# A change to a kernel

A Trainium2 kernel in Tile for eight cores. Each change is traced through the code before it is run; then its result is given, and at the end why.

## The inputs

From the reference program:

~~~python
kernel_name = 'mk_prb_d1_jaxref_r8_b42707'
_drawn_inputs = setup_float32
def setup_float32(seed: int=0):
    np.random.seed(seed)
    _w = jnp.asarray
    def _L0_attn_setup():
        import jax, jax.numpy as jnp
        import numpy as np
        B, T, D, R = (4, 256, 128, 32)
        key = jax.random.key(0)
        kx, ku = jax.random.split(key)
        x = jax.random.normal(kx, (B, T, D), dtype=jnp.float32)
        U = jax.random.normal(ku, (D, R), dtype=jnp.float32) * 0.05
        return {'x': x, 'U': U}
    _L0_attn_in = _L0_attn_setup()
    def _L0_ffn_setup():
        import jax, jax.numpy as jnp
        import numpy as np
        B, S, H = (4, 256, 128)
        E, K = (8, 2)
        I_R, I_S = (4 * H, 8 * H)
        CAP_FACTOR = 1.25
        SCALE = 1.0
        key = jax.random.key(0)
        ks = jax.random.split(key, 9)
        std = 0.02
        return {'x': jax.random.normal(ks[0], (B, S, H), jnp.float32), 'router_w': std * jax.random.normal(ks[1], (E, H), jnp.float32), 'rg': std * jax.random.normal(ks[2], (E, H, I_R), jnp.float32), 'ru': std * jax.random.normal(ks[3], (E, H, I_R), jnp.float32), 'rd': std * jax.random.normal(ks[4], (E, I_R, H), jnp.float32), 'sg': std * jax.random.normal(ks[5], (H, I_S), jnp.float32), 'su': std * jax.random.normal(ks[6], (H, I_S), jnp.float32), 'sd': std * jax.random.normal(ks[7], (I_S, H), jnp.float32)}
    _L0_ffn_in = _L0_ffn_setup()
    _d = {'L0_attn_x': _L0_attn_in['x'], 'L0_attn_U': _L0_attn_in['U'], 'L0_ffn_router_w': _L0_ffn_in['router_w'], 'L0_ffn_rg': _L0_ffn_in['rg'], 'L0_ffn_ru': _L0_ffn_in['ru'], 'L0_ffn_rd': _L0_ffn_in['rd'], 'L0_ffn_sg': _L0_ffn_in['sg'], 'L0_ffn_su': _L0_ffn_in['su'], 'L0_ffn_sd': _L0_ffn_in['sd']}
    _x0 = _d['L0_attn_x']
    _d['L0_attn_x'] = jax.random.normal(jax.random.fold_in(jax.random.key(0), 1), (4, 512, 128), dtype=_x0.dtype)
    del _x0
    return _d
def setup_float32(seed=0):
    import zlib
    import numpy as np
    out = dict(_drawn_inputs(seed))
    spreads = {}
    factors = {'L0_attn_U': 8.0,
     'L0_ffn_router_w': 8.0,
     'L0_ffn_rg': 8.0,
     'L0_ffn_ru': 8.0,
     'L0_ffn_rd': 8.0,
     'L0_ffn_sg': 6.802,
     'L0_ffn_su': 6.762,
     'L0_ffn_sd': 6.765}
    for name, (base, spread) in spreads.items():
        noise = np.random.default_rng([zlib.crc32(name.encode()), seed]).standard_normal(out[name].shape)
        drawn = base * np.exp(spread * noise) if base else spread * noise
        out[name] = jnp.asarray(drawn.astype(out[name].dtype))
    for name, factor in factors.items():
        out[name] = (out[name] * factor).astype(out[name].dtype)
    return out
def setup_inputs():
    return {k: jnp.asarray(v).astype(jnp.bfloat16) for k, v in setup_float32(0).items()}
~~~

## The kernel

This version passes the check below.

~~~python
import concourse.bass as bass
from concourse import mybir
A = mybir.AluOpType
F = mybir.ActivationFunctionType
AX = mybir.AxisListType
BF = mybir.dt.bfloat16
FH = mybir.dt.float16
FP = mybir.dt.float32
ENG = mybir.EngineType
CAP = 320
CHUNKS = [(0, 128), (128, 128), (256, 64)]
BIG = 512.0
OFFMAX = 400.0
LN_EPS = 1e-5
RMS_EPS = 1.1920928955078125e-07
NR = 130
def input_shard_spec():
    return {
        "L0_attn_x": (("core_a", "core_b"), "hbm", None),
        "L0_ffn_rg": (("core_a", "core_b", "hbm"), None, None),
        "L0_ffn_ru": (("core_a", "core_b", "hbm"), None, None),
        "L0_ffn_rd": (("core_a", "core_b", "hbm"), None, None),
    }
def kernel(tc, ins, outs):
    nc = tc.nc
    with (
        tc.sbuf_pool(name="sb", bufs=1) as sb,
        tc.psum_pool(name="ps", bufs=1) as ps,
        tc.manual_schedule(engines={ENG.PE, ENG.Activation, ENG.DVE, ENG.Pool, ENG.SP}),
    ):
        body(tc, nc, sb, ps, ins, outs)
def body(tc, nc, sb, ps, ins, outs):
    V, G, T, SC = nc.vector, nc.gpsimd, nc.tensor, nc.scalar
    x_d = ins["L0_attn_x"][:, :, :].rearrange("a t h -> (a t) h")
    out_d = outs[0][:, :, :].flatten_outer_dims().rearrange("(r p i) h -> p r (i h)", r=8, i=2)
    def S(shape, dtype, name):
        return sb.tile(shape, dtype, name=name)
    def P(shape, dtype, name, tag, bufs):
        return ps.tile(shape, dtype, name=name, tag=tag, bufs=bufs)
    x = S([128, 2, 128], BF, "x")
    nc.sync.dma_start(out=x[:], in_=x_d.rearrange("(i p) h -> p i h", i=2))
    SC.preload_act_table(F.Silu)
    rw = S([8, 128], BF, "rw")
    SC.dma_start(out=rw[:], in_=ins["L0_ffn_router_w"][:, :])
    sg = S([128, 1024], BF, "sg")
    nc.sync.dma_start(out=sg[:], in_=ins["L0_ffn_sg"][:, :])
    su = S([128, 1024], BF, "su")
    nc.sync.dma_start(out=su[:], in_=ins["L0_ffn_su"][:, :])
    u = S([128, 128], BF, "u")
    nc.sync.dma_start(out=u[:, 0:32], in_=ins["L0_attn_U"][:, :])
    rga = S([128, 512], BF, "rga")
    rgb = S([128, 512], BF, "rgb")
    rua = S([128, 512], BF, "rua")
    rub = S([128, 512], BF, "rub")
    for ta, tb, name in ((rga, rgb, "L0_ffn_rg"), (rua, rub, "L0_ffn_ru")):
        src = ins[name][:, :, :].rearrange("e h i -> h (e i)")
        nc.sync.dma_start(out=ta[1:128, :], in_=src[0:127, :])
        nc.sync.dma_start(out=ta[0:1, :], in_=src[127:128, :])
        nc.sync.dma_start(out=tb[:], in_=src[127:128, :].to_broadcast([128, 512]))
    rd = S([128, 4, 128], BF, "rd")
    nc.sync.dma_start(out=rd[:], in_=ins["L0_ffn_rd"][:, :, :].rearrange("e (p k) h -> p (e k) h", k=4))
    sd = S([128, 8, 128], BF, "sd")
    nc.sync.dma_start(out=sd[:], in_=ins["L0_ffn_sd"][:, :].rearrange("(p k) h -> p k h", k=8))
    xr = S([128, 2, 128], BF, "xr")
    nc.sync.dma_start(out=xr[:], in_=x_d.rearrange("(p i) h -> p i h", i=2))
    ones_b = S([128, 128], BF, "ones_b")
    V.memset(ones_b[:], 1.0)
    wz = S([128, 512], BF, "wz")
    V.memset(wz[:], 0.0)
    pid_v = V.partition_id()
    ident = S([128, 128], BF, "ident")
    G.affine_select(out=ident[:], in_=ones_b[:], pattern=[[-1, 128]], compare_op=A.is_equal,
                    fill=0.0, base=0, channel_multiplier=1)
    tri_i = S([128, 128], BF, "tri_i")
    G.affine_select(out=tri_i[:], in_=ones_b[:], pattern=[[1, 128]], compare_op=A.is_ge,
                    fill=0.0, base=0, channel_multiplier=-1)
    nhalf = S([128, 4], FP, "nhalf")
    G.memset(nhalf[:], -0.5)
    iota_c = S([128, 128, 8], BF, "iota_c")
    G.iota(iota_c[:], [[1, 128], [0, 8]], base=1, channel_multiplier=0,
           allow_small_or_imprecise_dtypes=True)
    cidx = S([128, 3], FP, "cidx")
    G.iota(cidx[:], [[128, 3]], base=int(BIG) + 1, channel_multiplier=1,
           allow_small_or_imprecise_dtypes=True)
    identh = S([128, 128], FH, "identh")
    G.tensor_copy(identh[:], ident[:])
    rmask = S([128, 32], FP, "rmask")
    V.memset(rmask[:, 0:16], 1.0)
    V.memset(rmask[:, 16:32], 0.0)
    zero16 = S([128, 16], FP, "zero16")
    V.memset(zero16[:], 0.0)
    offs = S([128, 17], FP, "offs")
    V.memset(offs[:, 0:1], 0.0)
    nones = S([32, 128], FP, "nones")
    V.memset(nones[:], 0.0)
    for c in (32, 64, 96):
        V.memset(nones[:, c:c + 1], -0.5)
    kq = S([128, 256], BF, "kq")
    qt = S([97, 256], BF, "qt")
    pwarm = P([128, 512], FP, "pwarm", "b", 1)
    def warm(n, cols=128):
        for _ in range(n):
            T.matmul(pwarm[:, 0:cols], lhsT=ones_b[:], rhs=wz[:, 0:cols], start=True, stop=True)
    msg = S([128, 32], BF, "msg")
    msg_all = S([128, 8, 32], BF, "msg_all")
    xw = S([128, 2 * NR + 16], BF, "xw")
    xw_all = S([128, 8, 2 * NR + 16], BF, "xw_all")
    xn = xw[:, 0:2 * NR].rearrange("p (i f) -> p i f", i=2)
    xn_all = xw_all[:, :, 0:2 * NR].rearrange("p r (i f) -> p r i f", i=2)
    kq_all = S([128, 8, 256], BF, "kq_all")
    eo = [S([n, 128], BF, f"eo{k}") for k, (_, n) in enumerate(CHUNKS)]
    eo_all = [S([n, 8, 128], BF, f"eo_all{k}") for k, (_, n) in enumerate(CHUNKS)]
    fin = S([128, 256], BF, "fin")
    fin_all = S([128, 8, 256], BF, "fin_all")
    V.memset(xn[:, :, 0:1], 0.0)
    V.memset(xn[:, :, 129:130], 1.0)
    V.memset(u[:, 32:128], 0.0)
    pid_t = T.partition_id()
    warm(2, 384)
    warm(1, 256)
    shared = [msg_all[:], xw_all[:], kq_all[:]] + [t[:] for t in eo_all] + [fin_all[:]]
    with tc.collective(replica_groups=[list(range(8))], shared_outs=shared, sems=8) as cc:
        s_msg, s_xa, s_xb, s_kq, s_e0, s_e1, s_e2, s_fin = cc.sems
        s_e = [s_e0, s_e1, s_e2]
        pid_g = G.partition_id()
        def bcast(dst, src, sem):
            n = cc.remote_dma_broadcast_einops(dst, src, remote_sem=sem, repeat="R p f -> S p R f")
            cc.wait_inc(sem, n, acquire=[dst])
        pxt = P([128, 2, 128], BF, "pxt", "sm", 2)
        for i in range(2):
            T.transpose(pxt[:, i], x[:, i], ident[:])
        prw = P([128, 8], BF, "prw", "sm", 2)
        T.transpose(prw[:], rw[:], ident[0:8, 0:8])
        xt = S([128, 2, 128], BF, "xt")
        rwt = S([128, 8], BF, "rwt")
        SC.copy(xt[:], pxt[:])
        SC.copy(rwt[:], prw[:])
        warm(5)
        st = S([128, 2, 6], FP, "st")
        mv = S([128, 2, 2], FP, "mv")
        for i in range(2):
            V.bn_stats(st[:, i], x[:, i])
        for i in range(2):
            V.bn_aggr(mv[:, i], st[:, i])
        pv = S([128, 4], FP, "pv")
        V.tensor_scalar(pv[:, 0:2], mv[:, :, 1], LN_EPS, None, A.add)
        V.tensor_scalar(pv[:, 2:4], mv[:, :, 1], 1.0 + RMS_EPS, RMS_EPS * LN_EPS, A.mult, A.add)
        rs = S([128, 4], FP, "rs")
        G.tensor_tensor(rs[:], pv[:], nhalf[:], A.pow)
        pws = P([128, 8], FP, "pws", "sm", 2)
        T.matmul(pws[:], lhsT=ones_b[:], rhs=rwt[:], start=True, stop=True)
        pl = P([128, 2, 8], FP, "pl", "a", 1)
        for i in range(2):
            T.matmul(pl[:, i], lhsT=xt[:, i], rhs=rwt[:], start=True, stop=True)
        warm(9)
        corr = S([128, 2, 8], FP, "corr")
        V.tensor_tensor(corr[:], pws[:].unsqueeze(1).to_broadcast([128, 2, 8]),
                        mv[:, :, 0:1].to_broadcast([128, 2, 8]), A.mult)
        lg = S([128, 2, 8], FP, "lg")
        m8 = S([128, 2, 8], FP, "m8")
        V.tensor_tensor(lg[:], pl[:], corr[:], A.subtract)
        for i in range(2):
            V.max(m8[:, i], lg[:, i])
        sel = S([128, 2, 8], BF, "sel")
        V.tensor_tensor(sel[:], lg[:], m8[:, :, 1:2].to_broadcast([128, 2, 8]), A.is_ge)
        pp = P([128, 2, 8], FP, "pp", "sm", 2)
        T.matmul(pp[:], lhsT=tri_i[:], rhs=sel[:], start=True, stop=True)
        pc = P([128, 16], FP, "pc", "a", 1)
        T.matmul(pc[:], lhsT=ones_b[:], rhs=sel[:].rearrange("p i e -> p (i e)"), start=True, stop=True)
        warm(2)
        sm = S([128, 2], FP, "sm")
        zb = S([128, 2], FP, "zb")
        V.tensor_tensor(sm[:], m8[:, :, 0], m8[:, :, 1], A.add)
        V.scalar_tensor_tensor(zb[:], sm[:], -0.5, rs[:, 2:4], A.mult, A.mult)
        th = S([128, 2, 8], FP, "th")
        for i in range(2):
            SC.activation(th[:, i], lg[:, i], F.Tanh, scale=rs[:, 2 + i:3 + i], bias=zb[:, i:i + 1])
        V.tensor_tensor(msg[:, 0:16].rearrange("p (i e) -> p i e", i=2), pp[:], sel[:], A.mult)
        V.tensor_copy(msg[:, 16:32], pc[:])
        bcast(msg_all[:], msg[:], s_msg)
        V.tensor_scalar(xn[:, 0, 1:129], x[:, 0], mv[:, 0, 0:1], rs[:, 0:1], A.subtract, A.mult)
        bcast(xw_all[:, :, 0:NR], xw[:, 0:NR], s_xa)
        V.tensor_scalar(xn[:, 1, 1:129], x[:, 1], mv[:, 1, 0:1], rs[:, 1:2], A.subtract, A.mult)
        V.tensor_scalar(xw[:, 2 * NR:], th[:].rearrange("p i e -> p (i e)"), 0.5, 0.5, A.mult, A.add)
        bcast(xw_all[:, :, NR:], xw[:, NR:], s_xb)
        qbig = S([128, 2, 8], FP, "qbig")
        V.scalar_tensor_tensor(qbig[:], pp[:], BIG, sel[:], A.add, A.mult)
        pxn = P([128, 2, 128], BF, "pxn", "sm", 2)
        for i in range(2):
            T.transpose(pxn[:, i], xn[:, i, 1:129], ident[:])
        warm(2)
        xnt = S([128, 256], BF, "xnt")
        SC.copy(xnt[:], pxn[:].rearrange("p i t -> p (i t)"))
        hs = S([128, 8, 256], BF, "hs")
        sgs = S([128, 8, 256], BF, "sgs")
        pus, pgs = [], []
        def shared_mm(c, tags=(("gu", 4), ("gu", 4))):
            pg = P([128, 2, 256], FP, f"pg{c}", *tags[0])
            pu = P([128, 2, 256], FP, f"pu{c}", *tags[1])
            pgs.append(pg)
            pus.append(pu)
            for j in range(2):
                T.matmul(pg[:, j], lhsT=sg[:, 2 * c + j::8], rhs=xnt[:], start=True, stop=True)
            for j in range(2):
                T.matmul(pu[:, j], lhsT=su[:, 2 * c + j::8], rhs=xnt[:], start=True, stop=True)
        def shared_silu(c):
            SC.activation(sgs[:, 2 * c:2 * c + 2], pgs[c][:], F.Silu)
            if c < 2:
                sus = S([128, 2, 256], BF, f"sus{c}")
                SC.copy(sus[:], pus[c][:])
                pus[c] = sus
        def shared_mult(c, eng):
            eng.tensor_tensor(hs[:, 2 * c:2 * c + 2], sgs[:, 2 * c:2 * c + 2], pus[c][:], A.mult)
        py = P([128, 256], FP, "py", "sm", 2)
        T.matmul(py[:], lhsT=u[:], rhs=xnt[:], start=True, stop=True)
        shared_mm(0)
        SC.copy(kq[0:32], py[0:32])
        shared_silu(0)
        shared_mm(1)
        qc = S([128, 2, 8, 2], BF, "qc")
        for j in (1, 0):
            V.tensor_copy(qc[:, j], msg_all[:].rearrange("p r (k i e) -> p k r i e", k=2, i=2)[:, j, :, :, bass.ds(pid_v, 1)]
                          .rearrange("p r i o -> p r (i o)"))
        V.tensor_tensor_scan(offs[:, 1:17], qc[:, 1].rearrange("p r i -> p (r i)"), zero16[:], 0.0, A.add, A.add)
        offi = S([128, 16], mybir.dt.int32, "offi")
        V.tensor_scalar(offi[:], offs[:, 0:16], float(CAP), None, A.min)
        oh = S([128, 128, 16], BF, "oh")
        for h in range(2):
            V.tensor_tensor(oh[:, :, 8 * h:8 * h + 8], iota_c[:],
                            qc[:, 0, 4 * h:4 * h + 4].rearrange("p r i -> p (r i)").unsqueeze(1).to_broadcast([128, 128, 8]),
                            A.is_equal)
        _, first = nc.values_load_multi_w_load_instructions(
            offi[0:1, :], engines=(ENG.PE,), min_val=0, max_val=CAP,
            skip_runtime_bounds_check_because="sums of counts, capped by the min above")
        own = S([128, 8, 16], FP, "own")
        G.tensor_tensor(own[:].rearrange("p e (r i) -> p e r i", i=2),
                        msg_all[:].rearrange("p r (k i e) -> p k e r i", k=2, i=2)[:, 1],
                        rmask[:, bass.ds(16 - 2 * pid_g, 16)].rearrange("p (r i) -> p r i", i=2)
                        .unsqueeze(1).to_broadcast([128, 8, 8, 2]), A.mult)
        G.memset(qt[0:64, :], 0.0)
        G.memset(qt[64:97, :], 1.0)
        ysq = S([32, 256], FP, "ysq")
        G.tensor_tensor(ysq[:], kq[0:32], kq[0:32], A.mult)
        rgd = S([128, 512], BF, "rgd")
        rud = S([128, 512], BF, "rud")
        G.tensor_tensor(rgd[:], rga[:], rgb[:], A.subtract)
        G.tensor_tensor(rud[:], rua[:], rub[:], A.subtract)
        V.tensor_copy(xn_all[:, :, :, 0], xw_all[:, :, 2 * NR:].rearrange("p r (i e) -> p r i e", i=2)
                      [:, :, :, bass.ds(pid_v, 1)].rearrange("p r i o -> p r (i o)"))
        offo = S([128, 2, 8], FP, "offo")
        V.tensor_reduce(offo[:, 0], own[:], AX.X, A.add)
        V.tensor_tensor(offo[:, 1], offo[:, 0], msg[:, 16:24], A.add)
        gpos = S([128, 2, 8], FH, "gpos")
        V.scalar_tensor_tensor(gpos[:], offo[:], OFFMAX, qbig[:], A.min, A.add)
        shared_silu(1)
        shared_mm(2)
        shared_silu(2)
        pxg = P([128, 512], FP, "pxg", "sm", 2)
        T.matmul(pxg[:], lhsT=ones_b[:], rhs=wz[:], start=True, stop=False)
        posb = S([128, 8, 2, 128], FH, "posb")
        pbs = {}
        def pos_mm(e2, tag):
            pb = P([128, 2, 2, 128], FP, f"pb{e2}", tag, 1)
            pbs[e2] = pb
            for j in range(2):
                for i in range(2):
                    e = e2 * 2 + j
                    T.matmul(pb[:, j, i], lhsT=gpos[:, i, e:e + 1].to_broadcast([128, 128]), rhs=identh[:], start=True, stop=True)
        def pos_copy(e2):
            SC.copy(posb[:, 2 * e2:2 * e2 + 2], pbs[e2][:])
        for t in range(16):
            T.matmul(pxg[:, bass.ds(first[t], 128)], lhsT=xn_all[:, t // 2, t % 2, 0:128], rhs=oh[:, :, t],
                     start=False, stop=(t == 15))
            if t == 6:
                pos_mm(0, "a")
            if t == 9:
                pos_mm(1, "b")
            if t == 12:
                shared_mm(3)
        pn = P([128, 256], FP, "pn", "sm", 2)
        T.matmul(pn[:], lhsT=u[:], rhs=xnt[:], start=True, stop=False)
        T.matmul(pn[:], lhsT=nones[:], rhs=ysq[:], start=False, stop=True)
        xgt = S([128, CAP], BF, "xgt")
        SC.copy(xgt[:, 0:128], pxg[:, 0:128])
        shared_mult(2, V)
        V.tensor_copy(xgt[:, 128:320], pxg[:, 128:320])
        shared_silu(3)
        shared_mult(3, V)
        SC.copy(kq[:], pn[:])
        G.tensor_copy(qt[0:33], kq[0:33])
        G.memset(kq[32:33, :], 1.0)
        V.tensor_tensor(kq[96:97, :], pn[96:97, :], kq[96:97, :], A.subtract)
        bcast(kq_all[0:97], kq[0:97], s_kq)
        shared_mult(0, G)
        shared_mult(1, G)
        eg = [S([128, 4, n], BF, f"eg{k}") for k, (_, n) in enumerate(CHUNKS)]
        eh = [S([128, 4, n], BF, f"eh{k}") for k, (_, n) in enumerate(CHUNKS)]
        wv = S([128, 3], FP, "wv")
        pe, peg, peu = [None] * 3, [None] * 3, [None] * 3
        gk = []
        def gate_up(k):
            c0, n = CHUNKS[k]
            peg[k] = P([128, 4, n], FP, f"peg{k}", "gu", 4)
            peu[k] = P([128, 4, n], FP, f"peu{k}", "gu", 4)
            for j in range(4):
                T.matmul(peg[k][:, j], lhsT=rgd[:, j::4], rhs=xgt[:, c0:c0 + n], start=True, stop=True)
            for j in range(4):
                T.matmul(peu[k][:, j], lhsT=rud[:, j::4], rhs=xgt[:, c0:c0 + n], start=True, stop=True)
        def silu_mult(k):
            SC.activation(eg[k][:], peg[k][:], F.Silu)
            V.tensor_tensor(eh[k][:], eg[k][:], peu[k][:], A.mult)
        def weights():
            pw = P([128, 3], FP, "pw", "sm", 2)
            for k, (c0, n) in enumerate(CHUNKS):
                T.matmul(pw[0:n, k:k + 1], lhsT=xgt[:, c0:c0 + n], rhs=ident[:, 0:1], start=True, stop=True)
            V.tensor_copy(wv[:, 0:2], pw[:, 0:2])
            V.tensor_copy(wv[0:64, 2:3], pw[0:64, 2:3])
        def down(k):
            n = CHUNKS[k][1]
            pe[k] = P([n, 128], FP, f"pe{k}", "sm", 2)
            for j in range(4):
                T.matmul(pe[k][:], lhsT=eh[k][:, j], rhs=rd[:, j], start=(j == 0), stop=(j == 3))
        def send(k):
            n = CHUNKS[k][1]
            V.tensor_scalar(eo[k][:], pe[k][:], wv[0:n, k:k + 1], None, A.mult)
            bcast(eo_all[k][:], eo[k][:], s_e[k])
        def combine_onehot(k):
            n = CHUNKS[k][1]
            g = S([n, 8, 256], BF, f"g{k}")
            V.tensor_scalar(g[:].rearrange("p e t -> p (e t)"), posb[0:n].rearrange("p e i t -> p (e i t)"),
                            cidx[0:n, k:k + 1], None, A.is_equal)
            gk.append(g)
        gate_up(0)
        gate_up(1)
        weights()
        silu_mult(0)
        silu_mult(1)
        pos_copy(0)
        down(0)
        send(0)
        gate_up(2)
        silu_mult(2)
        pos_copy(1)
        pos_mm(2, "a")
        down(1)
        send(1)
        pos_copy(2)
        pos_mm(3, "b")
        down(2)
        send(2)
        pos_copy(3)
        combine_onehot(0)
        kb = (pid_t // 2) * 2
        pr = S([128, 4, 256], BF, "pr")
        for c in range(2):
            psc = P([128, 2, 256], FP, f"psc{c}", "gu", 4)
            for j in range(2):
                T.matmul(psc[:, j], lhsT=kq_all[0:97, bass.ds(kb + c, 1), j * 128:(j + 1) * 128].rearrange("p r t -> p (r t)"),
                         rhs=qt[:], start=True, stop=True)
            SC.activation(pr[:, 2 * c:2 * c + 2], psc[:], F.Exp, scale=2.0)
        combine_onehot(1)
        combine_onehot(2)
        po = [P([128, 128], FP, "po0", "a", 1), P([128, 128], FP, "po1", "b", 1)]
        for i in range(2):
            for k in range(8):
                T.matmul(po[i][:], lhsT=hs[:, k, i::2], rhs=sd[:, k], start=(k == 0), stop=False)
        def combine(k):
            for i in range(2):
                for e in range(8):
                    T.matmul(po[i][:], lhsT=gk[k][:, e, i::2], rhs=eo_all[k][:, e], start=False, stop=(k == 2 and e == 7))
        combine(0)
        base = S([128, 2, 128], FP, "base")
        rinv = S([128, 2], FP, "rinv")
        for i in range(2):
            pav = P([128, 129], FP, f"pav{i}", "sm", 2)
            for j in range(4):
                T.matmul(pav[:], lhsT=pr[:, j, i::2],
                         rhs=xn_all[:, bass.ds(kb + j // 2, 1), j % 2, 1:130].rearrange("p r h -> p (r h)"),
                         start=(j == 0), stop=(j == 3))
            V.reciprocal(rinv[:, i:i + 1], pav[:, 128:129])
            V.scalar_tensor_tensor(base[:, i], pav[:, 0:128], rinv[:, i:i + 1], xr[:, i], A.mult, A.add)
        combine(1)
        combine(2)
        for i in range(2):
            V.tensor_tensor(fin[:, i * 128:(i + 1) * 128], base[:, i], po[i][:], A.add)
        bcast(fin_all[:], fin[:], s_fin)
    nc.sync.dma_start(out=out_d, in_=fin_all[:])
~~~

## The check

Each version is built for the chip and then run in the instruction-level simulator with its race detector on. The run must end, and the outputs must be finite and agree with the reference within bounds. A version can fail by a data race, a semaphore race, a deadlock, NaN or inf, wrong values, a read of memory that it has not written, or a refusal by the build. The simulator fills memory that was never written with NaN and refuses most reads of bytes that still belong to an earlier tile. Tile gives a tile its slot at its first write; tiles of one tag take their slots in the order in which the code first writes them, while other ready work may be reordered; a deadlock over slots is found when the kernel is built.

## Change 1, to the kernel above

~~~diff
--- before.py
+++ after.py
@@ -35,34 +35,33 @@
     out_d = outs[0][:, :, :].flatten_outer_dims().rearrange("(r p i) h -> p r (i h)", r=8, i=2)
     def S(shape, dtype, name):
         return sb.tile(shape, dtype, name=name)
-    def P(shape, dtype, name, tag, bufs):
-        return ps.tile(shape, dtype, name=name, tag=tag, bufs=bufs)
+    def P(shape, dtype, name, bank):
+        return ps.tile(shape, dtype, name=name, tag=bank, bufs=1)
     x = S([128, 2, 128], BF, "x")
     nc.sync.dma_start(out=x[:], in_=x_d.rearrange("(i p) h -> p i h", i=2))
-    SC.preload_act_table(F.Silu)
+    SC.preload_act_table(F.Sqrt)
     rw = S([8, 128], BF, "rw")
     SC.dma_start(out=rw[:], in_=ins["L0_ffn_router_w"][:, :])
     sg = S([128, 1024], BF, "sg")
     nc.sync.dma_start(out=sg[:], in_=ins["L0_ffn_sg"][:, :])
     su = S([128, 1024], BF, "su")
     nc.sync.dma_start(out=su[:], in_=ins["L0_ffn_su"][:, :])
-    u = S([128, 128], BF, "u")
-    nc.sync.dma_start(out=u[:, 0:32], in_=ins["L0_attn_U"][:, :])
+    u = S([128, 32], BF, "u")
+    nc.sync.dma_start(out=u[:], in_=ins["L0_attn_U"][:, :])
     rga = S([128, 512], BF, "rga")
     rgb = S([128, 512], BF, "rgb")
     rua = S([128, 512], BF, "rua")
     rub = S([128, 512], BF, "rub")
-    for ta, tb, name in ((rga, rgb, "L0_ffn_rg"), (rua, rub, "L0_ffn_ru")):
+    rd = S([128, 4, 128], BF, "rd")
+    sd = S([128, 8, 128], BF, "sd")
+    xr = S([128, 2, 128], BF, "xr")
+    def load_expert(ta, tb, name):
         src = ins[name][:, :, :].rearrange("e h i -> h (e i)")
         nc.sync.dma_start(out=ta[1:128, :], in_=src[0:127, :])
         nc.sync.dma_start(out=ta[0:1, :], in_=src[127:128, :])
         nc.sync.dma_start(out=tb[:], in_=src[127:128, :].to_broadcast([128, 512]))
-    rd = S([128, 4, 128], BF, "rd")
-    nc.sync.dma_start(out=rd[:], in_=ins["L0_ffn_rd"][:, :, :].rearrange("e (p k) h -> p (e k) h", k=4))
-    sd = S([128, 8, 128], BF, "sd")
-    nc.sync.dma_start(out=sd[:], in_=ins["L0_ffn_sd"][:, :].rearrange("(p k) h -> p k h", k=8))
-    xr = S([128, 2, 128], BF, "xr")
-    nc.sync.dma_start(out=xr[:], in_=x_d.rearrange("(p i) h -> p i h", i=2))
+    load_expert(rga, rgb, "L0_ffn_rg")
+    load_expert(rua, rub, "L0_ffn_ru")
     ones_b = S([128, 128], BF, "ones_b")
     V.memset(ones_b[:], 1.0)
     wz = S([128, 512], BF, "wz")
@@ -74,16 +73,19 @@
     tri_i = S([128, 128], BF, "tri_i")
     G.affine_select(out=tri_i[:], in_=ones_b[:], pattern=[[1, 128]], compare_op=A.is_ge,
                     fill=0.0, base=0, channel_multiplier=-1)
-    nhalf = S([128, 4], FP, "nhalf")
-    G.memset(nhalf[:], -0.5)
-    iota_c = S([128, 128, 8], BF, "iota_c")
-    G.iota(iota_c[:], [[1, 128], [0, 8]], base=1, channel_multiplier=0,
+    iota_c = S([128, 128, 4], BF, "iota_c")
+    G.iota(iota_c[:], [[1, 128], [0, 4]], base=1, channel_multiplier=0,
            allow_small_or_imprecise_dtypes=True)
     cidx = S([128, 3], FP, "cidx")
     G.iota(cidx[:], [[128, 3]], base=int(BIG) + 1, channel_multiplier=1,
            allow_small_or_imprecise_dtypes=True)
+    G.iota(cidx[64:128, 2:3], [[0, 1]], base=int(BIG) + 1 + 256, channel_multiplier=1,
+           allow_small_or_imprecise_dtypes=True)
     identh = S([128, 128], FH, "identh")
     G.tensor_copy(identh[:], ident[:])
+    eps2 = S([128, 2], FP, "eps2")
+    V.memset(eps2[:, 0:1], LN_EPS)
+    V.memset(eps2[:, 1:2], RMS_EPS * LN_EPS)
     rmask = S([128, 32], FP, "rmask")
     V.memset(rmask[:, 0:16], 1.0)
     V.memset(rmask[:, 16:32], 0.0)
@@ -91,13 +93,14 @@
     V.memset(zero16[:], 0.0)
     offs = S([128, 17], FP, "offs")
     V.memset(offs[:, 0:1], 0.0)
-    nones = S([32, 128], FP, "nones")
-    V.memset(nones[:], 0.0)
-    for c in (32, 64, 96):
-        V.memset(nones[:, c:c + 1], -0.5)
-    kq = S([128, 256], BF, "kq")
-    qt = S([97, 256], BF, "qt")
-    pwarm = P([128, 512], FP, "pwarm", "b", 1)
+    kq = S([33, 256], BF, "kq")
+    qt = S([33, 256], BF, "qt")
+    nrow = S([128, 2, 33], BF, "nrow")
+    V.memset(kq[32:33, :], 1.0)
+    V.memset(nrow[:], 0.0)
+    gpos = S([128, 4, 97], FH, "gpos")
+    G.memset(gpos[:], 0.0)
+    pwarm = P([128, 512], FP, "pwarm", "b")
     def warm(n, cols=128):
         for _ in range(n):
             T.matmul(pwarm[:, 0:cols], lhsT=ones_b[:], rhs=wz[:, 0:cols], start=True, stop=True)
@@ -107,29 +110,30 @@
     xw_all = S([128, 8, 2 * NR + 16], BF, "xw_all")
     xn = xw[:, 0:2 * NR].rearrange("p (i f) -> p i f", i=2)
     xn_all = xw_all[:, :, 0:2 * NR].rearrange("p r (i f) -> p r i f", i=2)
-    kq_all = S([128, 8, 256], BF, "kq_all")
+    kq_all = S([33, 8, 256], BF, "kq_all")
+    nk = S([128, 2], FP, "nk")
+    nk_all = S([128, 8, 2], FP, "nk_all")
     eo = [S([n, 128], BF, f"eo{k}") for k, (_, n) in enumerate(CHUNKS)]
-    eo_all = [S([n, 8, 128], BF, f"eo_all{k}") for k, (_, n) in enumerate(CHUNKS)]
+    eo_all = [S([128, 8, 128], BF, f"eo_all{k}") for k in range(3)]
     fin = S([128, 256], BF, "fin")
     fin_all = S([128, 8, 256], BF, "fin_all")
     V.memset(xn[:, :, 0:1], 0.0)
     V.memset(xn[:, :, 129:130], 1.0)
-    V.memset(u[:, 32:128], 0.0)
     pid_t = T.partition_id()
     warm(2, 384)
     warm(1, 256)
-    shared = [msg_all[:], xw_all[:], kq_all[:]] + [t[:] for t in eo_all] + [fin_all[:]]
-    with tc.collective(replica_groups=[list(range(8))], shared_outs=shared, sems=8) as cc:
-        s_msg, s_xa, s_xb, s_kq, s_e0, s_e1, s_e2, s_fin = cc.sems
+    shared = [msg_all[:], xw_all[:], kq_all[:], nk_all[:]] + [t[:] for t in eo_all] + [fin_all[:]]
+    with tc.collective(replica_groups=[list(range(8))], shared_outs=shared, sems=10) as cc:
+        s_msg, s_xa, s_xb, s_xc, s_kq, s_nk, s_e0, s_e1, s_e2, s_fin = cc.sems
         s_e = [s_e0, s_e1, s_e2]
         pid_g = G.partition_id()
         def bcast(dst, src, sem):
             n = cc.remote_dma_broadcast_einops(dst, src, remote_sem=sem, repeat="R p f -> S p R f")
             cc.wait_inc(sem, n, acquire=[dst])
-        pxt = P([128, 2, 128], BF, "pxt", "sm", 2)
+        pxt = P([128, 2, 128], BF, "pxt", "g0")
         for i in range(2):
             T.transpose(pxt[:, i], x[:, i], ident[:])
-        prw = P([128, 8], BF, "prw", "sm", 2)
+        prw = P([128, 8], BF, "prw", "g1")
         T.transpose(prw[:], rw[:], ident[0:8, 0:8])
         xt = S([128, 2, 128], BF, "xt")
         rwt = S([128, 8], BF, "rwt")
@@ -142,17 +146,18 @@
             V.bn_stats(st[:, i], x[:, i])
         for i in range(2):
             V.bn_aggr(mv[:, i], st[:, i])
-        pv = S([128, 4], FP, "pv")
-        V.tensor_scalar(pv[:, 0:2], mv[:, :, 1], LN_EPS, None, A.add)
-        V.tensor_scalar(pv[:, 2:4], mv[:, :, 1], 1.0 + RMS_EPS, RMS_EPS * LN_EPS, A.mult, A.add)
+        sq = S([128, 4], FP, "sq")
+        SC.activation(sq[:, 0:2], mv[:, :, 1], F.Sqrt, bias=eps2[:, 0:1])
+        SC.activation(sq[:, 2:4], mv[:, :, 1], F.Sqrt, scale=1.0 + RMS_EPS, bias=eps2[:, 1:2])
+        SC.preload_act_table(F.Silu)
         rs = S([128, 4], FP, "rs")
-        G.tensor_tensor(rs[:], pv[:], nhalf[:], A.pow)
-        pws = P([128, 8], FP, "pws", "sm", 2)
+        pws = P([128, 8], FP, "pws", "g2")
         T.matmul(pws[:], lhsT=ones_b[:], rhs=rwt[:], start=True, stop=True)
-        pl = P([128, 2, 8], FP, "pl", "a", 1)
+        pl = P([128, 2, 8], FP, "pl", "a")
         for i in range(2):
             T.matmul(pl[:, i], lhsT=xt[:, i], rhs=rwt[:], start=True, stop=True)
-        warm(9)
+        warm(7)
+        V.reciprocal(rs[:], sq[:])
         corr = S([128, 2, 8], FP, "corr")
         V.tensor_tensor(corr[:], pws[:].unsqueeze(1).to_broadcast([128, 2, 8]),
                         mv[:, :, 0:1].to_broadcast([128, 2, 8]), A.mult)
@@ -161,13 +166,16 @@
         V.tensor_tensor(lg[:], pl[:], corr[:], A.subtract)
         for i in range(2):
             V.max(m8[:, i], lg[:, i])
+        for i in range(2):
+            G.tensor_scalar(xn[:, i, 1:129], x[:, i], mv[:, i, 0:1], rs[:, i:i + 1], A.subtract, A.mult)
+            if i == 0:
+                bcast(xw_all[:, :, 0:NR], xw[:, 0:NR], s_xa)
         sel = S([128, 2, 8], BF, "sel")
         V.tensor_tensor(sel[:], lg[:], m8[:, :, 1:2].to_broadcast([128, 2, 8]), A.is_ge)
-        pp = P([128, 2, 8], FP, "pp", "sm", 2)
+        pp = P([128, 2, 8], FP, "pp", "s1")
         T.matmul(pp[:], lhsT=tri_i[:], rhs=sel[:], start=True, stop=True)
-        pc = P([128, 16], FP, "pc", "a", 1)
+        pc = P([128, 16], FP, "pc", "g3")
         T.matmul(pc[:], lhsT=ones_b[:], rhs=sel[:].rearrange("p i e -> p (i e)"), start=True, stop=True)
-        warm(2)
         sm = S([128, 2], FP, "sm")
         zb = S([128, 2], FP, "zb")
         V.tensor_tensor(sm[:], m8[:, :, 0], m8[:, :, 1], A.add)
@@ -178,45 +186,59 @@
         V.tensor_tensor(msg[:, 0:16].rearrange("p (i e) -> p i e", i=2), pp[:], sel[:], A.mult)
         V.tensor_copy(msg[:, 16:32], pc[:])
         bcast(msg_all[:], msg[:], s_msg)
-        V.tensor_scalar(xn[:, 0, 1:129], x[:, 0], mv[:, 0, 0:1], rs[:, 0:1], A.subtract, A.mult)
-        bcast(xw_all[:, :, 0:NR], xw[:, 0:NR], s_xa)
-        V.tensor_scalar(xn[:, 1, 1:129], x[:, 1], mv[:, 1, 0:1], rs[:, 1:2], A.subtract, A.mult)
+        bcast(xw_all[:, :, NR:2 * NR], xw[:, NR:2 * NR], s_xb)
+        pxn = P([128, 2, 128], BF, "pxn", "s0")
+        for i in range(2):
+            T.transpose(pxn[:, i], xn[:, i, 1:129], ident[:])
+        xnt = S([128, 256], BF, "xnt")
+        V.tensor_copy(xnt[:], pxn[:].rearrange("p i t -> p (i t)"))
         V.tensor_scalar(xw[:, 2 * NR:], th[:].rearrange("p i e -> p (i e)"), 0.5, 0.5, A.mult, A.add)
-        bcast(xw_all[:, :, NR:], xw[:, NR:], s_xb)
+        bcast(xw_all[:, :, 2 * NR:], xw[:, 2 * NR:], s_xc)
         qbig = S([128, 2, 8], FP, "qbig")
         V.scalar_tensor_tensor(qbig[:], pp[:], BIG, sel[:], A.add, A.mult)
-        pxn = P([128, 2, 128], BF, "pxn", "sm", 2)
-        for i in range(2):
-            T.transpose(pxn[:, i], xn[:, i, 1:129], ident[:])
-        warm(2)
-        xnt = S([128, 256], BF, "xnt")
-        SC.copy(xnt[:], pxn[:].rearrange("p i t -> p (i t)"))
+        for t in (rd, sd, xr):
+            G.memset(t[0:1, 0, 0:1], 0.0)
+        nc.sync.dma_start(out=rd[:], in_=ins["L0_ffn_rd"][:, :, :].rearrange("e (p k) h -> p (e k) h", k=4))
+        nc.sync.dma_start(out=sd[:], in_=ins["L0_ffn_sd"][:, :].rearrange("(p k) h -> p k h", k=8))
+        nc.sync.dma_start(out=xr[:], in_=x_d.rearrange("(p i) h -> p i h", i=2))
         hs = S([128, 8, 256], BF, "hs")
         sgs = S([128, 8, 256], BF, "sgs")
-        pus, pgs = [], []
-        def shared_mm(c, tags=(("gu", 4), ("gu", 4))):
-            pg = P([128, 2, 256], FP, f"pg{c}", *tags[0])
-            pu = P([128, 2, 256], FP, f"pu{c}", *tags[1])
-            pgs.append(pg)
-            pus.append(pu)
+        pus, pgs = [None] * 4, [None] * 4
+        def shared_g(c, bank):
+            pgs[c] = P([128, 2, 256], FP, f"pg{c}", bank)
             for j in range(2):
-                T.matmul(pg[:, j], lhsT=sg[:, 2 * c + j::8], rhs=xnt[:], start=True, stop=True)
+                T.matmul(pgs[c][:, j], lhsT=sg[:, 2 * c + j::8], rhs=xnt[:], start=True, stop=True)
+        def shared_u(c, bank):
+            pus[c] = P([128, 2, 256], FP, f"pu{c}", bank)
             for j in range(2):
-                T.matmul(pu[:, j], lhsT=su[:, 2 * c + j::8], rhs=xnt[:], start=True, stop=True)
+                T.matmul(pus[c][:, j], lhsT=su[:, 2 * c + j::8], rhs=xnt[:], start=True, stop=True)
         def shared_silu(c):
             SC.activation(sgs[:, 2 * c:2 * c + 2], pgs[c][:], F.Silu)
-            if c < 2:
-                sus = S([128, 2, 256], BF, f"sus{c}")
-                SC.copy(sus[:], pus[c][:])
-                pus[c] = sus
+        def shared_up(c):
+            sus = S([128, 2, 256], BF, f"sus{c}")
+            SC.copy(sus[:], pus[c][:])
+            pus[c] = sus
         def shared_mult(c, eng):
             eng.tensor_tensor(hs[:, 2 * c:2 * c + 2], sgs[:, 2 * c:2 * c + 2], pus[c][:], A.mult)
-        py = P([128, 256], FP, "py", "sm", 2)
+        py = P([32, 256], FP, "py", "s0")
         T.matmul(py[:], lhsT=u[:], rhs=xnt[:], start=True, stop=True)
-        shared_mm(0)
-        SC.copy(kq[0:32], py[0:32])
+        pyt = P([128, 2, 32], FP, "pyt", "s1")
+        for i in range(2):
+            T.matmul(pyt[:, i], lhsT=xnt[:, i * 128:(i + 1) * 128], rhs=u[:], start=True, stop=True)
+        shared_g(0, "g0")
+        SC.copy(kq[0:32], py[:])
+        yt = S([128, 2, 32], BF, "yt")
+        SC.copy(yt[:], pyt[:])
         shared_silu(0)
-        shared_mm(1)
+        shared_u(0, "g1")
+        shared_up(0)
+        shared_g(1, "g2")
+        shared_silu(1)
+        shared_u(1, "g3")
+        shared_up(1)
+        shared_g(2, "a")
+        shared_u(2, "b")
+        shared_g(3, "g0")
         qc = S([128, 2, 8, 2], BF, "qc")
         for j in (1, 0):
             V.tensor_copy(qc[:, j], msg_all[:].rearrange("p r (k i e) -> p k r i e", k=2, i=2)[:, j, :, :, bass.ds(pid_v, 1)]
@@ -225,10 +247,15 @@
         offi = S([128, 16], mybir.dt.int32, "offi")
         V.tensor_scalar(offi[:], offs[:, 0:16], float(CAP), None, A.min)
         oh = S([128, 128, 16], BF, "oh")
-        for h in range(2):
-            V.tensor_tensor(oh[:, :, 8 * h:8 * h + 8], iota_c[:],
-                            qc[:, 0, 4 * h:4 * h + 4].rearrange("p r i -> p (r i)").unsqueeze(1).to_broadcast([128, 128, 8]),
+        def dispatch_onehot(h):
+            V.tensor_tensor(oh[:, :, 4 * h:4 * h + 4], iota_c[:],
+                            qc[:, 0, 2 * h:2 * h + 2].rearrange("p r i -> p (r i)").unsqueeze(1).to_broadcast([128, 128, 4]),
                             A.is_equal)
+        dispatch_onehot(0)
+        V.tensor_copy(xn_all[:, :, :, 0], xw_all[:, :, 2 * NR:].rearrange("p r (i e) -> p r i e", i=2)
+                      [:, :, :, bass.ds(pid_v, 1)].rearrange("p r i o -> p r (i o)"))
+        for h in range(1, 4):
+            dispatch_onehot(h)
         _, first = nc.values_load_multi_w_load_instructions(
             offi[0:1, :], engines=(ENG.PE,), min_val=0, max_val=CAP,
             skip_runtime_bounds_check_because="sums of counts, capped by the min above")
@@ -237,151 +264,155 @@
                         msg_all[:].rearrange("p r (k i e) -> p k e r i", k=2, i=2)[:, 1],
                         rmask[:, bass.ds(16 - 2 * pid_g, 16)].rearrange("p (r i) -> p r i", i=2)
                         .unsqueeze(1).to_broadcast([128, 8, 8, 2]), A.mult)
-        G.memset(qt[0:64, :], 0.0)
-        G.memset(qt[64:97, :], 1.0)
-        ysq = S([32, 256], FP, "ysq")
-        G.tensor_tensor(ysq[:], kq[0:32], kq[0:32], A.mult)
+        ysq = S([128, 2, 32], FP, "ysq")
+        G.tensor_tensor(ysq[:], yt[:], yt[:], A.mult)
         rgd = S([128, 512], BF, "rgd")
         rud = S([128, 512], BF, "rud")
-        G.tensor_tensor(rgd[:], rga[:], rgb[:], A.subtract)
-        G.tensor_tensor(rud[:], rua[:], rub[:], A.subtract)
-        V.tensor_copy(xn_all[:, :, :, 0], xw_all[:, :, 2 * NR:].rearrange("p r (i e) -> p r i e", i=2)
-                      [:, :, :, bass.ds(pid_v, 1)].rearrange("p r i o -> p r (i o)"))
         offo = S([128, 2, 8], FP, "offo")
         V.tensor_reduce(offo[:, 0], own[:], AX.X, A.add)
+        V.tensor_reduce(nk[:], ysq[:], AX.X, A.add, negate=True)
         V.tensor_tensor(offo[:, 1], offo[:, 0], msg[:, 16:24], A.add)
-        gpos = S([128, 2, 8], FH, "gpos")
-        V.scalar_tensor_tensor(gpos[:], offo[:], OFFMAX, qbig[:], A.min, A.add)
-        shared_silu(1)
-        shared_mm(2)
+        V.tensor_scalar(nrow[:, :, 32], nk[:], 0.5, None, A.mult)
+        for i in range(2):
+            V.scalar_tensor_tensor(gpos[:, i::2, 0::32], offo[:, i].rearrange("p (k j) -> p j k", j=2), OFFMAX,
+                                   qbig[:, i].rearrange("p (k j) -> p j k", j=2), A.min, A.add)
+        G.tensor_copy(qt[0:32], kq[0:32])
+        bcast(kq_all[:], kq[:], s_kq)
+        bcast(nk_all[:], nk[:], s_nk)
+        V.tensor_tensor(rgd[:], rga[:], rgb[:], A.subtract)
+        V.tensor_tensor(rud[:], rua[:], rub[:], A.subtract)
+        shared_mult(0, G)
+        shared_mult(1, G)
         shared_silu(2)
-        pxg = P([128, 512], FP, "pxg", "sm", 2)
+        pxg = P([128, 512], FP, "pxg", "s0")
         T.matmul(pxg[:], lhsT=ones_b[:], rhs=wz[:], start=True, stop=False)
-        posb = S([128, 8, 2, 128], FH, "posb")
-        pbs = {}
-        def pos_mm(e2, tag):
-            pb = P([128, 2, 2, 128], FP, f"pb{e2}", tag, 1)
-            pbs[e2] = pb
-            for j in range(2):
-                for i in range(2):
-                    e = e2 * 2 + j
-                    T.matmul(pb[:, j, i], lhsT=gpos[:, i, e:e + 1].to_broadcast([128, 128]), rhs=identh[:], start=True, stop=True)
-        def pos_copy(e2):
-            SC.copy(posb[:, 2 * e2:2 * e2 + 2], pbs[e2][:])
         for t in range(16):
             T.matmul(pxg[:, bass.ds(first[t], 128)], lhsT=xn_all[:, t // 2, t % 2, 0:128], rhs=oh[:, :, t],
                      start=False, stop=(t == 15))
-            if t == 6:
-                pos_mm(0, "a")
-            if t == 9:
-                pos_mm(1, "b")
-            if t == 12:
-                shared_mm(3)
-        pn = P([128, 256], FP, "pn", "sm", 2)
-        T.matmul(pn[:], lhsT=u[:], rhs=xnt[:], start=True, stop=False)
-        T.matmul(pn[:], lhsT=nones[:], rhs=ysq[:], start=False, stop=True)
+        pgt = P([97, 4, 128], FP, "pgt", "s1")
+        for m in range(4):
+            T.matmul(pgt[:, m], lhsT=gpos[:, m], rhs=identh[:], start=True, stop=True)
+        shared_u(3, "g1")
+        pnw = P([128, 260], FP, "pnw", "s0")
+        pnr, pw = pnw[0:33, 0:256].rearrange("p (i t) -> p i t", i=2), pnw[:, 256:259]
+        for i in range(2):
+            T.matmul(pnr[:, i], lhsT=nrow[:, i], rhs=ident[:], start=True, stop=True)
         xgt = S([128, CAP], BF, "xgt")
         SC.copy(xgt[:, 0:128], pxg[:, 0:128])
+        V.tensor_copy(xgt[:, 128:320], pxg[:, 128:320])
+        gt = S([97, 512], FH, "gt")
+        SC.copy(gt[:], pgt[:].rearrange("k m t -> k (m t)"))
+        posb = S([128, 8, 256], FH, "posb")
+        for k in range(4):
+            G.partition_broadcast(posb[:, 2 * k:2 * k + 2].rearrange("p e t -> p (e t)"), gt[32 * k:32 * k + 1, :])
+        shared_silu(3)
+        SC.copy(qt[32:33, :], pnr[32:33].rearrange("p i t -> p (i t)"))
         shared_mult(2, V)
-        V.tensor_copy(xgt[:, 128:320], pxg[:, 128:320])
-        shared_silu(3)
-        shared_mult(3, V)
-        SC.copy(kq[:], pn[:])
-        G.tensor_copy(qt[0:33], kq[0:33])
-        G.memset(kq[32:33, :], 1.0)
-        V.tensor_tensor(kq[96:97, :], pn[96:97, :], kq[96:97, :], A.subtract)
-        bcast(kq_all[0:97], kq[0:97], s_kq)
-        shared_mult(0, G)
-        shared_mult(1, G)
         eg = [S([128, 4, n], BF, f"eg{k}") for k, (_, n) in enumerate(CHUNKS)]
         eh = [S([128, 4, n], BF, f"eh{k}") for k, (_, n) in enumerate(CHUNKS)]
         wv = S([128, 3], FP, "wv")
         pe, peg, peu = [None] * 3, [None] * 3, [None] * 3
-        gk = []
-        def gate_up(k):
+        def gate_up(k, bg, bu):
             c0, n = CHUNKS[k]
-            peg[k] = P([128, 4, n], FP, f"peg{k}", "gu", 4)
-            peu[k] = P([128, 4, n], FP, f"peu{k}", "gu", 4)
+            if bg == bu:
+                both = P([128, 2, 4, n], FP, f"pegu{k}", bg)
+                peg[k], peu[k] = both[:, 0], both[:, 1]
+            else:
+                peg[k] = P([128, 4, n], FP, f"peg{k}", bg)[:]
+                peu[k] = P([128, 4, n], FP, f"peu{k}", bu)[:]
             for j in range(4):
                 T.matmul(peg[k][:, j], lhsT=rgd[:, j::4], rhs=xgt[:, c0:c0 + n], start=True, stop=True)
             for j in range(4):
                 T.matmul(peu[k][:, j], lhsT=rud[:, j::4], rhs=xgt[:, c0:c0 + n], start=True, stop=True)
-        def silu_mult(k):
-            SC.activation(eg[k][:], peg[k][:], F.Silu)
-            V.tensor_tensor(eh[k][:], eg[k][:], peu[k][:], A.mult)
+        def silu(k):
+            SC.activation(eg[k][:], peg[k], F.Silu)
+        def mult(k):
+            V.tensor_tensor(eh[k][:], eg[k][:], peu[k], A.mult)
         def weights():
-            pw = P([128, 3], FP, "pw", "sm", 2)
             for k, (c0, n) in enumerate(CHUNKS):
                 T.matmul(pw[0:n, k:k + 1], lhsT=xgt[:, c0:c0 + n], rhs=ident[:, 0:1], start=True, stop=True)
             V.tensor_copy(wv[:, 0:2], pw[:, 0:2])
             V.tensor_copy(wv[0:64, 2:3], pw[0:64, 2:3])
-        def down(k):
+        def down(k, bank):
             n = CHUNKS[k][1]
-            pe[k] = P([n, 128], FP, f"pe{k}", "sm", 2)
+            pe[k] = P([n, 128], FP, f"pe{k}", bank)
             for j in range(4):
                 T.matmul(pe[k][:], lhsT=eh[k][:, j], rhs=rd[:, j], start=(j == 0), stop=(j == 3))
         def send(k):
             n = CHUNKS[k][1]
             V.tensor_scalar(eo[k][:], pe[k][:], wv[0:n, k:k + 1], None, A.mult)
-            bcast(eo_all[k][:], eo[k][:], s_e[k])
-        def combine_onehot(k):
-            n = CHUNKS[k][1]
-            g = S([n, 8, 256], BF, f"g{k}")
-            V.tensor_scalar(g[:].rearrange("p e t -> p (e t)"), posb[0:n].rearrange("p e i t -> p (e i t)"),
-                            cidx[0:n, k:k + 1], None, A.is_equal)
-            gk.append(g)
-        gate_up(0)
-        gate_up(1)
+            bcast(eo_all[k][0:n], eo[k][:], s_e[k])
+        gate_up(0, "g2", "g3")
         weights()
-        silu_mult(0)
-        silu_mult(1)
-        pos_copy(0)
-        down(0)
+        gate_up(1, "a", "b")
+        silu(0)
+        shared_mult(3, V)
+        gate_up(2, "g0", "g0")
+        silu(1)
+        mult(0)
+        silu(2)
+        SC.preload_act_table(F.Exp)
+        mult(1)
+        down(0, "s0")
         send(0)
-        gate_up(2)
-        silu_mult(2)
-        pos_copy(1)
-        pos_mm(2, "a")
-        down(1)
+        mult(2)
+        down(1, "s1")
         send(1)
-        pos_copy(2)
-        pos_mm(3, "b")
-        down(2)
+        kb = (pid_t // 2) * 2
+        kb_v = (pid_v // 2) * 2
+        nb = S([128, 4], FP, "nb")
+        V.tensor_copy(nb[:].rearrange("p (r i) -> p r i", i=2), nk_all[:, bass.ds(kb_v, 2)])
+        pr = S([128, 4, 256], BF, "pr")
+        def scores(c, bank):
+            psc = P([128, 2, 256], FP, f"psc{c}", bank)
+            for j in range(2):
+                T.matmul(psc[:, j], lhsT=kq_all[:, bass.ds(kb + c, 1), j * 128:(j + 1) * 128].rearrange("p r t -> p (r t)"),
+                         rhs=qt[:], start=True, stop=True)
+            for j in range(2):
+                SC.activation(pr[:, 2 * c + j], psc[:, j], F.Exp, scale=2.0, bias=nb[:, 2 * c + j:2 * c + j + 1])
+        scores(0, "g1")
+        down(2, "s0")
         send(2)
-        pos_copy(3)
-        combine_onehot(0)
-        kb = (pid_t // 2) * 2
-        pr = S([128, 4, 256], BF, "pr")
-        for c in range(2):
-            psc = P([128, 2, 256], FP, f"psc{c}", "gu", 4)
-            for j in range(2):
-                T.matmul(psc[:, j], lhsT=kq_all[0:97, bass.ds(kb + c, 1), j * 128:(j + 1) * 128].rearrange("p r t -> p (r t)"),
-                         rhs=qt[:], start=True, stop=True)
-            SC.activation(pr[:, 2 * c:2 * c + 2], psc[:], F.Exp, scale=2.0)
-        combine_onehot(1)
-        combine_onehot(2)
-        po = [P([128, 128], FP, "po0", "a", 1), P([128, 128], FP, "po1", "b", 1)]
+        scores(1, "g2")
+        po = P([128, 2, 128], FP, "po", "a")
         for i in range(2):
             for k in range(8):
-                T.matmul(po[i][:], lhsT=hs[:, k, i::2], rhs=sd[:, k], start=(k == 0), stop=False)
+                T.matmul(po[:, i], lhsT=hs[:, k, i::2], rhs=sd[:, k], start=(k == 0 and i == 0), stop=False)
+        gk = [S([128, 8, 256], BF, "gk0"), S([128, 8, 256], BF, "gk1"), S([128, 4, 256], BF, "gk2")]
+        def combine_onehot(k, h):
+            a = 4 * h
+            V.tensor_scalar(gk[k][:, a:a + 4].rearrange("p e t -> p (e t)"), posb[:, a:a + 4].rearrange("p e t -> p (e t)"),
+                            cidx[:, k:k + 1], None, A.is_equal)
         def combine(k):
+            ne = 4 if k == 2 else 8
             for i in range(2):
-                for e in range(8):
-                    T.matmul(po[i][:], lhsT=gk[k][:, e, i::2], rhs=eo_all[k][:, e], start=False, stop=(k == 2 and e == 7))
+                for e in range(ne):
+                    T.matmul(po[:, i], lhsT=gk[k][:, e, i::2], rhs=eo_all[k][:, e], start=False,
+                             stop=(k == 2 and i == 1 and e == ne - 1))
+        combine_onehot(0, 0)
+        combine_onehot(0, 1)
+        combine_onehot(1, 0)
+        combine_onehot(1, 1)
+        for h in range(2):
+            V.tensor_scalar(gk[2][64 * h:64 * h + 64].rearrange("p e t -> p (e t)"),
+                            posb[64 * h:64 * h + 64, 4 * h:4 * h + 4].rearrange("p e t -> p (e t)"),
+                            cidx[64 * h:64 * h + 64, 2:3], None, A.is_equal)
+        V.tensor_copy(eo_all[2][64:128, 0:4], eo_all[2][0:64, 4:8])
+        pav = P([128, 2, 129], FP, "pav", "s1")
+        for i in range(2):
+            for j in range(4):
+                T.matmul(pav[:, i], lhsT=pr[:, j, i::2],
+                         rhs=xn_all[:, bass.ds(kb + j // 2, 1), j % 2, 1:130].rearrange("p r h -> p (r h)"),
+                         start=(j == 0), stop=(j == 3))
         combine(0)
         base = S([128, 2, 128], FP, "base")
         rinv = S([128, 2], FP, "rinv")
         for i in range(2):
-            pav = P([128, 129], FP, f"pav{i}", "sm", 2)
-            for j in range(4):
-                T.matmul(pav[:], lhsT=pr[:, j, i::2],
-                         rhs=xn_all[:, bass.ds(kb + j // 2, 1), j % 2, 1:130].rearrange("p r h -> p (r h)"),
-                         start=(j == 0), stop=(j == 3))
-            V.reciprocal(rinv[:, i:i + 1], pav[:, 128:129])
-            V.scalar_tensor_tensor(base[:, i], pav[:, 0:128], rinv[:, i:i + 1], xr[:, i], A.mult, A.add)
+            V.reciprocal(rinv[:, i:i + 1], pav[:, i, 128:129])
+        for i in range(2):
+            V.scalar_tensor_tensor(base[:, i], pav[:, i, 0:128], rinv[:, i:i + 1], xr[:, i], A.mult, A.add)
         combine(1)
         combine(2)
-        for i in range(2):
-            V.tensor_tensor(fin[:, i * 128:(i + 1) * 128], base[:, i], po[i][:], A.add)
+        V.tensor_tensor(fin[:], base[:].rearrange("p i h -> p (i h)"), po[:].rearrange("p i h -> p (i h)"), A.add)
         bcast(fin_all[:], fin[:], s_fin)
     nc.sync.dma_start(out=out_d, in_=fin_all[:])
~~~

### Trace

1. Inventory in diff order.
 - `P` now takes a bank name, with `bufs=1`. Tags are g0-g3, a, b, s0, s1.
 - The Sqrt table is preloaded. `u` is [128,32]. `rd`/`sd`/`xr` loads move later.
 - `nhalf` and `nones` go. `iota_c` is narrower, `cidx[64:128, 2:3]` is rewritten, and `eps2`, `nrow`, a padded `gpos`, 33-row `kq`/`qt` and `nk`/`nk_all` are new.
 - `eo_all` always has 128 rows. There are ten semaphores, with `s_xc` and `s_nk` added.
 - The pow on Pool becomes Sqrt plus reciprocal. `xn` is made on Pool and sent earlier.
 - The shared expert's banks are laid out by hand. The squared norm is split into a query row and a key bias.
 - `posb` comes from `partition_broadcast`. `pnw` holds two uses.
 - Chunk 2 of the combine is folded onto 128 partitions. `po` and `pav` each share one bank.

2. Bank count and sizes. Eight names make eight banks. The largest tiles are 512 fp32 columns (`pg*`, `pgt`, `pegu2` as 2·4·64). `pnw` is 260 and `pav` 258. Each fits 2 KiB.

3. Slot chains, each with the reader that frees the slot.
 - g0: pxt (`SC.copy(xt)`), pg0 (`shared_silu(0)`), pg3 (`shared_silu(3)`), pegu2.
 - g1: prw, pu0 (`shared_up(0)`), pu3 (`shared_mult(3, V)`), psc0.
 - g2: pws (corr), pg1 (`shared_silu(1)`), peg0 (`silu(0)`), psc1.
 - g3: pc, pu1, peu0.
 - a: pl, pg2, peg1 (`silu(1)`), po.
 - b: pwarm, pu2 (`shared_mult(2, V)`), peu1.
 - s1: pp (msg and qbig), pyt, pgt, pe1, pav.
 - s0: pxn, py, pxg, pnw, pe0, pe2.
 In all but one, the freeing reader is written before the next tile's first write.

4. The exception is pxg to pnw. `T.matmul(pnr[:, i], ...)` precedes `SC.copy(xgt[:, 0:128], pxg...)` and `V.tensor_copy(xgt[:, 128:320], ...)`. Is it a cycle? PE stops there until both copies end. On ACT the copy follows `shared_silu(2)`, which needs pg2, issued before the pxg loop. On DVE it follows the `rgd`/`rud` subtracts, `gpos` and `nrow`, none of which needs a PE result after pxg. The copies need only `stop=(t == 15)`, earlier on PE. So no cycle: both copies can run while PE waits.

5. Later engine order, checked for cycles.
 - `gate_up(0)` needs xgt and rgd.
 - `weights()` rewrites pnw's bank and waits for `SC.copy(qt[32:33, :], ...)`. That copy sits behind `shared_silu(3)`, whose pg3 was issued before pxg.
 - DVE then runs the wv copies, `shared_mult(3, V)`, mult 0, mult 1, send 0, mult 2, send 1.
 - psc0 needs `shared_mult(3, V)`; pe2 needs send 0; pav needs send 1. All lie ahead of anything that depends on them.

6. Accumulation bits. The `po` matmul with `k == 0 and i == 0` clears the bank's bits. i=1, k=0 has `start=False` on columns 128-255, whose bits are clear, so it overwrites and later terms add. That is the idiom in the Trainium skill's PSUM page: first_mm only on the first matmul in the bank. `pav` i=1 starts after i=0 has ended; clearing bits leaves data. `pw` columns are single matmuls, so a later start does no harm to earlier ones or to pnr.

7. Positions. For i, `gpos[:, i::2, 0::32]` names m = i, i+2 and columns 0, 32, 64, 96, giving shape [128,2,4]. The sources `(k j) -> p j k` have the same shape. Expert 2k+j, half i lands at m=2j+i, column 32k. The matmul with `identh` puts it in pgt row 32k, column (2j+i)·128+t. `posb[:, 2k:2k+2]` flattens as j·256+i·128+t, so these agree. Values stay below 400+512+128=1040, exact in fp16. Zeros come from `G.memset(gpos[:], 0.0)`, so all 97 rows of `gt` are defined.

8. `partition_broadcast` reads `gt[32 * k:32 * k + 1, :]`, SBUF on Pool. Memory is legal. The Trainium skill does not state this instruction's start-partition rule; starts 0, 32, 64 and 96 are quadrant starts. This remains a residual risk.

9. Folded chunk 2. `gk[2]` rows 0-63 take experts 0-3, rows 64-127 take experts 4-7. `eo_all[2][64:128, 0:4]` is copied from `[0:64, 4:8]` after the acquired broadcast into `[0:n]`. Remote writes never touch rows 64-127. The needed index for row 64+q is 513+256+q. The iota has `base=int(BIG) + 1 + 256, channel_multiplier=1` on a slice starting at 64, so it is right if channels count from the slice's start. The printed lines do not show that convention; the base chosen fits it. All 128·4 rows read by `combine(2)` are written.

10. Attention. `kq[32]` is 1, `qt[32]` is pnr row 32, i.e. 0.5·nk = -½|y_q|². ACT computes 2·(y·y_q - ½|y_q|²) + nb, with nb = -|y_k|². The bf16 rounding of the query term is common to all keys of a query and cancels through column 129's ones. With U scaled by 8, |y|² is about 650, so rounding gives an exponent offset of a few units: no overflow, and the denominator stays nonzero from the diagonal. Key order: `nk[p, i]` is token i·128+p, psc's half j is token j·128+p, and nb index 2c+j matches. `qt` rows 0-31 come from Pool, row 32 from ACT; `kq[32]` from DVE's memset. Every row is written.

11. Normalisation. `sq[:, 0:2]` is √(var+eps), `sq[:, 2:4]` is √(var(1+RMS_EPS)+RMS_EPS·LN_EPS); `V.reciprocal` restores the removed powers. `eps2` is set beforehand. Does any bcast leave before its bytes exist? Columns 0 and 129 are memset; `xn[:, 0]` is written before `s_xa`, `xn[:, 1]` before `s_xb`, and the gates before `s_xc`. Ten names unpack ten semaphores, one per broadcast. The DVE write to `xn_all[..., 0]` overlaps ranges acquired from xa and xb and reads xc.

12. Moved loads. Each one-element `G.memset(t[0:1, 0, 0:1], 0.0)` is followed by a DMA that rewrites the same bytes; Tile orders that pair, and `rd`, `sd`, `xr` are full before their readers. `oh` takes four trips of four columns: h=0 covers r 0-1, h=3 covers r 6-7. No operand puts Pool on PSUM: mults 0 and 1 read `sus`, mults 2 and 3 stay on DVE.

13. Weighing. No step leads to a failure. The riskiest access is the rewrite of s0 by `pnr` before pxg's readers appear; `SC.copy(xgt[:, 0:128], pxg[:, 0:128])` and its DVE partner close it, since neither depends on pnw. The open risks are the slice convention of the iota and the operand rules of the broadcast. The forecast is a pass.

Verdict before the run: it passes the check (chance of passing: 77 in 100).

### Result

The version passed the check.

## Why change 1 passed

A near version deadlocked:

~~~text
concourse.bass_interp.DeadlockException: Deadlock detected!
Tile pw_435 (needed by I-436, InstMatmult from kernel.py::332) is waiting for a slot of tag 's0' of pool 'ps' (bufs=1); all of that tag's slots are held by pnr_403.
If the tiles on a line above must be live at the same time, raise bufs= for their tag or give some of them another tag.
Core 0, ins I-437, InstMatmult from kernel.py::332 deadlocked waiting for instruction I-436, InstMatmult from kernel.py::332 to start in instruction I-437
Core 0, ins I-438, InstMatmult from kernel.py::332 deadlocked waiting for instruction I-437, InstMatmult from kernel.py::332 to start in instruction I-438
[cut]
~~~

From that version to this one:

~~~diff
--- before.py
+++ after.py
@@ -294,5 +294,6 @@
             T.matmul(pgt[:, m], lhsT=gpos[:, m], rhs=identh[:], start=True, stop=True)
         shared_u(3, "g1")
-        pnr = P([33, 2, 128], FP, "pnr", "s0")
+        pnw = P([128, 260], FP, "pnw", "s0")
+        pnr, pw = pnw[0:33, 0:256].rearrange("p (i t) -> p i t", i=2), pnw[:, 256:259]
         for i in range(2):
             T.matmul(pnr[:, i], lhsT=nrow[:, i], rhs=ident[:], start=True, stop=True)
@@ -306,4 +307,5 @@
             G.partition_broadcast(posb[:, 2 * k:2 * k + 2].rearrange("p e t -> p (e t)"), gt[32 * k:32 * k + 1, :])
         shared_silu(3)
+        SC.copy(qt[32:33, :], pnr[32:33].rearrange("p i t -> p (i t)"))
         shared_mult(2, V)
         eg = [S([128, 4, n], BF, f"eg{k}") for k, (_, n) in enumerate(CHUNKS)]
@@ -328,5 +330,4 @@
             V.tensor_tensor(eh[k][:], eg[k][:], peu[k], A.mult)
         def weights():
-            pw = P([128, 3], FP, "pw", "s0")
             for k, (c0, n) in enumerate(CHUNKS):
                 T.matmul(pw[0:n, k:k + 1], lhsT=xgt[:, c0:c0 + n], rhs=ident[:, 0:1], start=True, stop=True)
@@ -358,5 +359,4 @@
         down(1, "s1")
         send(1)
-        SC.copy(qt[32:33, :], pnr[32:33].rearrange("p i t -> p (i t)"))
         kb = (pid_t // 2) * 2
         kb_v = (pid_v // 2) * 2
@@ -378,5 +378,5 @@
         for i in range(2):
             for k in range(8):
-                T.matmul(po[:, i], lhsT=hs[:, k, i::2], rhs=sd[:, k], start=(k == 0), stop=False)
+                T.matmul(po[:, i], lhsT=hs[:, k, i::2], rhs=sd[:, k], start=(k == 0 and i == 0), stop=False)
         gk = [S([128, 8, 256], BF, "gk0"), S([128, 8, 256], BF, "gk1"), S([128, 4, 256], BF, "gk2")]
         def combine_onehot(k, h):
~~~

The easiest place to break is bank s0, where with one slot the score row `pnr` and the gate columns `pw` follow each other. Here `pnw = P([128, 260], FP, "pnw", "s0")` holds both: `pnr` is `pnw[0:33, 0:256]`, `pw` is `pnw[:, 256:259]`. So `weights()` asks for no new slot.

The near version gave `pw` its own tile on s0. Its message says `pw_435` waits for a slot of tag 's0' held by `pnr_403`. The only reader of `pnr`, `SC.copy(qt[32:33, :], ...)`, stood after `send(1)`. `send(1)` reads `pe[1]`, and `send(0)` before it reads `wv`, which is copied from `pw`. PE's `down` matmuls also come after `weights()`. With engine order kept, the likely cycle is: `pw` needs the slot, the slot needs the copy, and ACT reaches the copy only after `silu(0)`, whose `peg0` matmuls precede `weights()`, and `silu(1)`, whose `gate_up(1)` matmuls follow `weights()` on PE. The message names the slot, not that ACT leg.

The next slot of s0, `pe0`, now waits on the qt copy and the `wv` copies, all written before `down(0, "s0")`.

The rule that follows: a tag with bufs=1 must have its holder's readers reachable before the next tile's first write.

The trace in hindsight. The forecast was right. Steps 3 to 5 decide it: the s0 chain, with pnr and pw inside one pnw and the qt copy right after `shared_silu(3)`.

Step 3's "In all but one, the freeing reader is written before the next tile's first write" holds when the eight chains are recounted: only pxg to pnw is out of order. 

Step 8 rested on an unstated start rule for `partition_broadcast`, and step 9 on the iota's slice convention; the passing run settles both for the simulator, not for a chip. Step 6 closed the `po` bit question, which the near version had with `start=(k == 0)`; its deadlock came first, so that fault's effect was not run.

To carry over. When tiles are moved to single-slot PSUM tags under a manual schedule, check for each tile that its last reader can be reached on its own engine without any work that follows the next tile's first write.
